# A change to a kernel

A Trainium2 kernel in raw Bass. Each change is traced through the code before it is run; then its result is given, and at the end why.

## The inputs

From the reference program:

~~~python
kernel_name = 'mk_gnn_preln_d1_gnn_r8_7dddfc'
_drawn_inputs = setup_inputs
def setup_inputs(seed: int=0):
    np.random.seed(seed)
    _w = jnp.asarray
    def _rec_inputs():
        import jax
        import jax.numpy as jnp
        _gk = jax.random.key(seed)
        x = -0.0003713 + 1 * jax.random.normal(jax.random.fold_in(_gk, 1), (6250, 256), jnp.float32)
        _s = jax.random.randint(jax.random.fold_in(_gk, 2), (50000,), 0, 6250, jnp.int32)
        _d = jax.random.randint(jax.random.fold_in(_gk, 3), (50000,), 0, 6250, jnp.int32)
        _loop = jnp.arange(6250, dtype=jnp.int32)
        src = jnp.concatenate([_s, _d, _loop])
        dst = jnp.concatenate([_d, _s, _loop])
        _o = jnp.argsort(dst, stable=True)
        src = src[_o]
        dst = dst[_o]
        return (x, src, dst)
    x, src, dst = _rec_inputs()
    def _L0_gnn_setup():
        import jax, jax.numpy as jnp
        import numpy as np
        N, E, D, K, L = (6250, 200000, 256, 4, 2)
        TAU = 1.0
        def _scatter_mean(src, row, num_segments):
            sums = jax.ops.segment_sum(src, row, num_segments=num_segments)
            cnt = jax.ops.segment_sum(jnp.ones((src.shape[0],), dtype=src.dtype), row, num_segments=num_segments)
            return sums / jnp.maximum(cnt, 1.0)[:, None]
        key = jax.random.key(seed)
        k1, k2, k3, k4, k5 = jax.random.split(key, 5)
        x = jax.random.normal(k1, (N, D), dtype=jnp.float32)
        edge_index = jax.random.randint(k2, (2, E), 0, N, dtype=jnp.int64)
        lim_w = float(np.sqrt(6.0 / (2 * D + D)))
        W = jax.random.uniform(k3, (L, K, 2 * D, D), minval=-lim_w, maxval=lim_w, dtype=jnp.float32)
        lim_e = float(np.sqrt(1.0 / D))
        envW = jax.random.uniform(k4, (L, D, K), minval=-lim_e, maxval=lim_e, dtype=jnp.float32)
        envb = jax.random.uniform(k5, (L, K), minval=-lim_e, maxval=lim_e, dtype=jnp.float32)
        return {'x': x, 'edge_index': edge_index, 'W': W, 'envW': envW, 'envb': envb}
    _L0_gnn_all = _L0_gnn_setup()
    _L0_gnn_in = {k: v for k, v in _L0_gnn_all.items() if k in ('W', 'envW', 'envb')}
    del _L0_gnn_all
    return {'x': x, 'src': src, 'dst': dst, 'L0_gnn_W': _L0_gnn_in['W'], 'L0_gnn_envW': _L0_gnn_in['envW'], 'L0_gnn_envb': _L0_gnn_in['envb']}
def setup_inputs(seed=0):
    import zlib
    import numpy as np
    out = dict(_drawn_inputs(seed))
    spreads = {}
    factors = {'L0_gnn_envb': 4.672}
    for name, (base, spread) in spreads.items():
        noise = np.random.default_rng([zlib.crc32(name.encode()), seed]).standard_normal(out[name].shape)
        drawn = base * np.exp(spread * noise) if base else spread * noise
        out[name] = jnp.asarray(drawn.astype(out[name].dtype))
    for name, factor in factors.items():
        out[name] = (out[name] * factor).astype(out[name].dtype)
    return out
~~~

## The kernel

This version passes the check below. Parts that the changes do not touch are left out, as marked.

~~~python
from contextlib import ExitStack
import concourse.bass as bass
from concourse import mybir
P = 128
ALU = mybir.AluOpType
ACT = mybir.ActivationFunctionType
AX = mybir.AxisListType
F32 = mybir.dt.float32
BF16 = mybir.dt.bfloat16
F16 = mybir.dt.float16
F32R = mybir.dt.float32r
I32 = mybir.dt.int32
I16 = mybir.dt.int16
U8 = mybir.dt.uint8
LN_EPS = 1e-5
NO_NODE = 1 << 20
FAR = 1 << 14
UT = 2
# ... lines 19 to 24 stand in the diff
HIGH_BITS = -(1 << 12)
STAGE = 4
def gnn_kernel(nc, x, src, dst, W, envW, envb, out):
    N, D = x.shape
    E = src.shape[0]
    L, K, D2, _ = W.shape
    DC = D // P
    CC = D2 // P
    NB = -(-N // P)
    TAIL = N - (NB - 1) * P
    R = (NB - 1) // (PER_ROUND + 1)
    SPARSE = R * PER_ROUND + 1
    DENSE = R
    R_ALL = (NB - 1) // PER_ROUND
    ORDER = PER_ROUND + 1
    assert SPARSE + DENSE == NB and L == 2 and TAIL < P and PER_ROUND == 3
    assert R_ALL * PER_ROUND + 1 == NB
    U = -(-E // (P * UT * RU)) * RU
# ... lines 43 to 46 left out
    CH = next(c for c in range(1, 99) if PAIRS % c == 0 and PAIRS // c <= P)
    PR = PAIRS // CH
    assert UT == 2 and RU % 2 == 0 and STREAM < (1 << LO_BITS) and NB * P < FAR < 1 << 15
    XG = -(-NB // LOAD)
    HALF = K * D // 2
    assert PAIRS <= HALF
    WPB = -(-P // WIN)
    WPAIRS = WPB // 2
    WINS = DENSE * WPB
    WC = next(c for c in range(1, 99) if DENSE % c == 0 and WINS // c <= P)
    WP = WINS // WC
    KEYS = NB * WIN
    assert WPB % 2 == 0 and sum(PAIRS_IN) == WPAIRS and len(PAIRS_IN) == PER_ROUND and 2 * KEYS <= 512
    assert WINS <= HALF and E >= P
    DIV = 1024 // WIN + 1
    assert all((b * DIV) >> 10 == b // WIN for b in range(P))
    ROW = 2 * D + 2
# ... lines 64 to 70 stand in the diff
    TT = RR + 1
    PN = TT + 1
    ctx = ExitStack()
    def sb(name, shape, dt=F32):
        return ctx.enter_context(nc.sbuf_tensor(name, shape, dt))
    def psum(name, shape):
        return ctx.enter_context(nc.psum_tensor(name, shape, F32))
    def sem(name):
        return ctx.enter_context(nc.semaphore(name))
    def take(eng, s, n=1):
        eng.wait_ge(s, n)
        eng.sem_inc(s, -n)
    with ctx:
        zp_dram = [nc.dram_tensor(f"zp{l}_dram", (NB * P, 2 * D), F32).ap() for l in range(L)]
        z1_dram = nc.dram_tensor("z1_dram", (NB * P, D), F32).ap()
        a_dram = nc.dram_tensor("a_dram", (DENSE, P, NB * P), U8).ap()
        src_dram = nc.dram_tensor("src_dram", (P, TILES), I32).ap()
# ... lines 88 to 129 left out
        s_x = [sem(f"x{g}_loaded") for g in range(XG)]
# ... lines 131 to 158 left out
        s_hst = [sem(f"h{g}_stored") for g in range(XG)]
# ... lines 160 to 168 left out
        s_keyfree = sem("keys_free")
        s_win = [sem(f"window_pair{p}_summed") for p in range(2)]
        s_wfree = [sem(f"window_pair{p}_free") for p in range(2)]
        s_evac = sem("window_pair_moved")
        s_ast = sem("counts_stored")
        s_ald = sem("counts_loaded")
# ... lines 175 to 200 left out
        s_zload = [sem(f"z1_parts{g}_loaded") for g in range(XG)]
# ... lines 202 to 210 left out
        with edge_ctx:
# ... lines 212 to 218 left out
            stats = ed("stats", [P, LOAD + 1, 6])
# ... lines 220 to 225 left out
            xs_two = ed("xs", [P, 2, LOAD, D])
# ... lines 227 to 230 left out
            win_edge = ed("win_edge", [P, DENSE, WPB])
# ... lines 232 to 253 left out
            assert 2 * NB <= D
            compared = ed("compared", [PR, CH, 2, WINS])
            spare = w_sb[:].rearrange("p c k o -> p (c k o)")
            high = spare[:, 0:LOAD * D].rearrange("p (t d) -> p t d", d=D)
            third = spare[:, LOAD * D:2 * LOAD * D].rearrange("p (t d) -> p t d", d=D)
            assert 2 * LOAD * D <= CC * K * D
# ... lines 260 to 270 left out
            def load_edges(eng, tile_i, array, first, signal):
                n = E - first
                full, rest = divmod(n, 2 * P)
                whole = min(full // PR, CH)
                eng.dma_start(tile_i[:, 0:whole, :], array[first:first + whole * PR * 2 * P].rearrange(
                    "(c p e) -> p c e", p=PR, e=2 * P)).then_inc(signal, 16)
                left = full - whole * PR
                if left:
                    a = first + whole * PR * 2 * P
                    eng.dma_start(tile_i[0:left, whole, :], array[a:a + left * 2 * P].rearrange(
                        "(p e) -> p e", e=2 * P)).then_inc(signal, 16)
                if rest:
                    a = first + full * 2 * P
                    eng.dma_start(tile_i[left:left + 1, whole, 0:rest], array[a:a + rest].rearrange(
                        "(o e) -> o e", o=1)).then_inc(signal, 16)
            def edge_dmas(first):
                full, rest = divmod(E - first, 2 * P)
                return 16 * (1 + (1 if full % PR else 0) + (1 if rest else 0))
            def xrange(g):
                return g * LOAD, min((g + 1) * LOAD, NB)
            def value(t):
                return rows_of(t // LOAD)[:, t % LOAD, :]
            with nc.Block() as block:
                @block.sync
                def _(sp):
# ... lines 296 to 316 left out
                    for g in range(XG):
                        a, b = xrange(g)
                        sp.wait_ge(s_low, g + 1)
                        if g + 3 < XG:
# ... lines 321 to 330 left out
                def _(pool):
                    last = CH - 1
                    nc.gpsimd.memset(src_i[:, last, :], 0).then_inc(s_pad, 1)
                    nc.gpsimd.memset(dst_i[:, last, :], NO_NODE).then_inc(s_pad, 1)
# ... lines 335 to 347 left out
                    nc.gpsimd.iota(win_edge[:], pattern=[[P, DENSE], [WIN, WPB]], base=SPARSE * P, channel_multiplier=0,
# ... lines 349 to 356 left out
                    nc.gpsimd.memset(nxt_i[:, last, :], NO_NODE + 1).then_inc(s_pad, 1)
# ... lines 358 to 371 left out
                    for g in range(EDGES_AT, XG):
                        low_part(g)
                    for g in range(XG):
                        pool.wait_ge(s_hst[g], 16)
                @block.vector
                def _(dve):
# ... lines 378 to 460 left out
                    def make_keys():
# ... lines 462 to 464 left out
                        assert 5 * WINS <= 2 * LOAD * D
# ... lines 466 to 482 left out
                    def make_plan():
# ... lines 484 to 509 left out
                        settle(nc.vector.tensor_scalar(plan[:, DM:DM + R_ALL + 2], round_no[:], float(DENSE - 1), None,
                                                       ALU.min))
                        settle(nc.vector.tensor_scalar(turns_f[:, 0:1], every, float(R_ALL - R), float(R), ALU.mult,
# ... lines 513 to 528 left out
                    for g in range(XG):
# ... lines 530 to 540 left out
                    take_high(XG - 1)
# ... lines 542 to 547 left out
                    dve.wait_ge(s_low, XG)
# ... lines 549 to 553 left out
                def _(act):
# ... lines 555 to 565 left out
                    for g in range(XG):
                        a, b = xrange(g)
                        act.wait_ge(s_norm, 2 * g + 2)
                        for t in range(a, b):
                            if t == b - 2 and g + 1 < XG:
# ... lines 571 to 575 left out
                    place_high(XG - 1)
# ... lines 577 to 626 left out
            return main_ctx.enter_context(nc.sbuf_tensor(name, shape, dt))
        STRAIGHT, PLACES = 9, 10
        EARLY = 8
        with main_ctx:
            ring = mb("ring", [P, RU, UT, ROW], F32R)
            onehot = mb("onehot", [P, PLACES, UT, P], F32R)
            counts_sb = mb("counts_sb", [P, NB, P], U8)
            win_lo = mb("win_lo", [P, 2 * max(PAIRS_IN), P], BF16)
            win_key = mb("win_key", [P, 2 * max(PAIRS_IN), KEYS], BF16)
            stage = mb("stage", [P, 2, STAGE, P], F32R)
            def rounds_of(eng):
                return eng.value_load(plan[0:1, RR:RR + 1], min_val=R, max_val=R_ALL)
            def turns_of(eng):
                units = eng.value_load(plan[0:1, TT:TT + 1], min_val=2 * RU, max_val=STREAM + RU - 1)
                return nc.s_assert_within(eng.snap(units // RU), 2, -(-STREAM // RU),
                                          skip_runtime_bounds_check_because="units + RU - 1 over RU")
            def sparse_block(eng, r, i):
# ... lines 644 to 652 stand in the diff
                return eng.value_load(plan[0:1, bass.ds(r + DM, 1)], min_val=0, max_val=DENSE - 1)
            def units_of(eng, blk):
                packed = eng.value_load(plan[0:1, bass.ds(blk + BP, 1)], min_val=1 << LO_BITS,
                                        max_val=(STREAM << LO_BITS) + STREAM)
                lo = nc.s_assert_within(eng.snap(packed % (1 << LO_BITS)), 0, STREAM - 1,
                                        skip_runtime_bounds_check_because="packed so")
                hi = nc.s_assert_within(eng.snap(packed >> LO_BITS), 1, STREAM,
                                        skip_runtime_bounds_check_because="packed so")
                return lo, hi
# ... lines 662 to 668 stand in the diff
                eng.dma_start(zp[:, a:b, 0:2 * D].bitcast(F32), zp_dram[1][a * P:b * P, :].rearrange(
                    "(t p) d -> p t d", p=P)).then_inc(s_zload[g], 16)
            with nc.Block() as block:
                @block.gpsimd
                def _(pool):
                    turns = turns_of(pool)
                    pool.wait_ge(s_srcst, 16)
                    nc.gpsimd.memset(ring[:, :, :, 2 * D:].bitcast(F32), 1.0).then_inc(s_ones, 1)
                    for l in range(L):
                        if l:
                            pool.wait_ge(s_z1[0], 1)
                        with pool.Fori(0, turns) as turn:
                            for k in range(RU):
                                if k % (RU // 2) == 0:
                                    take(pool, s_idx[l][k // (RU // 2)], 16)
                                take(pool, s_free[l])
                                for t in range(UT):
# ... lines 686 to 691 left out
                def _(sp):
                    for h in range(2):
                        sp.sem_inc(s_idx[0][h], 16)
# ... lines 695 to 697 left out
                    for l in range(L):
                        if l:
# ... lines 700 to 706 left out
                            for g in range(XG - 2):
                                reload_rows(sp, g)
                            sp.wait_ge(s_z1[1], 1)
                        with sp.Fori(0, turns) as turn:
                            after = sp.snap((turn + 1) % TURNS_ALL)
                            for k in range(RU):
                                sp.wait_ge(s_gath[l][k], turn * (16 * UT) + 16 * UT)
                                sp.sem_inc(s_landed[l], 1)
# ... lines 715 to 722 left out
                def _(dve):
# ... lines 724 to 728 left out
                    dve.sem_inc(s_mixfree[0], 1)
                    dve.sem_inc(s_mixfree[1], 1)
                    dve.sem_inc(s_lgfree, 1)
                    dve.sem_inc(s_keyfree, 2)
                    others_from = dve.alloc_register("others_from")
                    others_to = dve.alloc_register("others_to")
                    def compare(u, place, units=1):
                        first = dve.snap((u % U) * UT)
                        n = units * UT
                        return nc.vector.tensor_tensor(
                            onehot[:, place:place + units, :, :].rearrange("p u t n -> p (u t) n"),
                            nodes[:].unsqueeze(1).to_broadcast([P, n, P]),
                            dst_t[:, bass.ds(first, n)].unsqueeze(2).to_broadcast([P, n, P]),
# ... lines 742 to 749 left out
                    def compare_first(blk):
                        lo, hi = units_of(dve, blk)
                        n = dve.snap(hi - lo)
                        settle(nc.vector.tensor_scalar(nodes[:], node0[:], block_base[:, bass.ds(blk, 1)], None,
                                                       ALU.add))
                        compare(lo, 0).then_inc(s_ohset[0], 1)
                        with dve.If(n >= STRAIGHT):
                            compare(unit_no(lo + 1), 1, 2).then_inc(s_ohset[1], 1)
                        with dve.Else():
                            for i in range(1, 3):
                                with dve.If(n > i):
                                    compare(unit_no(lo + i), i)
                            dve.sem_inc(s_ohset[1], 1)
                    def compare_next(blk):
                        lo, hi = units_of(dve, blk)
                        n = dve.snap(hi - lo)
                        with dve.If(n >= STRAIGHT):
                            for i in range(3, STRAIGHT - 2, 2):
                                compare(unit_no(lo + i), i, 2).then_inc(s_ohset[(i + 1) // 2], 1)
                        with dve.Else():
                            for i in range(3, STRAIGHT - 1):
                                with dve.If(n > i):
                                    compare(unit_no(lo + i), i)
                            for i in range(3, STRAIGHT - 2, 2):
                                dve.sem_inc(s_ohset[(i + 1) // 2], 1)
                        with dve.If(n >= STRAIGHT):
                            with dve.If(n > STRAIGHT):
                                compare(unit_no(lo + STRAIGHT), STRAIGHT)
                            compare(unit_no(lo + STRAIGHT - 2), STRAIGHT - 2, 2).then_inc(s_ohset[4], 1)
                        with dve.Else():
                            compare(lo, 0).then_inc(s_ohset[4], 1)
                        dve.reg_mov(others_from, lo + PLACES)
                        dve.reg_mov(others_to, hi)
                    def window_keys(dn, g, i):
                        a, b = (0, 2) if i == 0 else (2, PAIRS_IN[g])
                        take(dve, s_keyfree)
                        w = nc.s_assert_within(dve.snap(dn * WPB + 2 * (PAIR_FROM[g] + a)), 0, WINS - 2 * (b - a),
                                               skip_runtime_bounds_check_because="windows of one block")
                        n = 2 * (b - a)
                        nc.vector.tensor_tensor(
                            win_lo[:, 2 * a:2 * b, :], lo16[:].unsqueeze(1).to_broadcast([P, n, P]),
                            lo_w[:, bass.ds(w, n)].unsqueeze(2).to_broadcast([P, n, P]), ALU.is_equal)
                        nc.vector.tensor_tensor(
                            win_key[:, 2 * a:2 * b, :], key16[:].unsqueeze(1).to_broadcast([P, n, KEYS]),
                            key_w[:, bass.ds(w, n)].unsqueeze(2).to_broadcast([P, n, KEYS]),
                            ALU.is_equal).then_inc(s_key[i], 1)
# ... lines 796 to 806 left out
                    def take_logits(l):
                        take(dve, s_logit)
                        settle(nc.vector.tensor_tensor(logits[:], lg_ps[:, 0:K], bias[:, l * K:(l + 1) * K], ALU.add))
                        dve.sem_inc(s_lgfree, 1)
# ... lines 811 to 815 left out
                    def combine_half(i):
# ... lines 817 to 828 left out
                        if i == 0:
                            dve.sem_inc(s_mixfree[0], 1)
                    def result():
                        take(dve, s_over)
                        dve.sem_inc(s_mixfree[1], 1)
                        take(dve, s_xin, 16)
                        take(dve, s_ofree)
                        nc.vector.scalar_tensor_tensor(out=z_out[:], in0=mix[:], scalar=0.0, in1=x_in,
                                                       op0=ALU.max, op1=ALU.add).then_inc(s_res, 1)
                    def split():
                        take(dve, s_hi)
                        settle(nc.vector.tensor_scalar(parts[:, 0:D].bitcast(I32), z_out[:].bitcast(I32), HIGH_BITS,
                                                       None, ALU.bitwise_and))
                        nc.vector.tensor_tensor(parts[:, D:2 * D], z_out[:], parts[:, 0:D],
                                                ALU.subtract).then_inc(s_lo, 1)
                    for l in range(L):
                        first = l == 0
# ... lines 846 to 856 stand in the diff
                            dn = dense_no(dve, r)
# ... lines 858 to 873 stand in the diff
                                    split()
                                if build:
# ... lines 876 to 885 stand in the diff
                                        compare_first(sparse_block(dve, more, 1))
                                combine_half(1)
                                if not first:
                                    result()
                            if first:
                                split()
                        take_logits(l)
                        take_weights()
                        combine_half(0)
                        combine_half(1)
                        if first:
                            split()
                        else:
                            result()
                @block.scalar
                def _(act):
                    rounds = rounds_of(act)
                    act.sem_inc(s_zfs, 16)
                    act.sem_inc(s_hls, 16)
                    act.sem_inc(s_out, 16)
                    for p in range(2):
                        act.sem_inc(s_wfree[p], 1)
                    act.sem_inc(s_sfree, 2)
                    def fill_stage(g):
                        take(act, s_sfree)
                        n = min(STAGE, NB - g * STAGE)
                        nc.scalar.activation(stage[:, g % 2, 0:n, :], counts_sb[:, g * STAGE:g * STAGE + n, :],
                                             ACT.Copy).then_inc(s_staged, 1)
# ... lines 914 to 919 stand in the diff
                            nc.scalar.activation(counts_sb[:, :, at:at + 2 * WIN].rearrange(
                                "p c (v n) -> p c v n", n=WIN), two, ACT.Copy).then_inc(s_evac, 1)
                        else:
                            nc.scalar.activation(counts_sb[:, :, at:at + WIN], two[:, :, 0, :],
                                                 ACT.Copy).then_inc(s_evac, 1)
                            nc.scalar.activation(counts_sb[:, :, at + WIN:P], two[:, :, 1, 0:P - at - WIN],
                                                 ACT.Copy).then_inc(s_evac, 1)
                            take(act, s_evac)
                        take(act, s_evac)
                        act.sem_inc(s_wfree[p], 1)
                    def store_counts(dn):
                        act.dma_start(a_dram[bass.ds(dn, 1), :, :].rearrange("o p e -> p (o e)"),
                                      counts_sb[:].rearrange("p c n -> p (c n)")).then_inc(s_ast, 16)
                    THIRD = -(-NB // 3)
                    def load_counts(dn, i):
                        a, b = i * THIRD, min((i + 1) * THIRD, NB)
                        act.dma_start(counts_sb[:, a:b, :].rearrange("p c n -> p (c n)"),
                                      a_dram[bass.ds(dn, 1), :, a * P:b * P].rearrange(
                                          "o p e -> p (o e)")).then_inc(s_ald, 16)
# ... lines 939 to 959 left out
                    def scale_z(l, par):
                        take(act, s_wts)
                        nc.scalar.activation(mix[:], z_in[:, par, :], ACT.Copy, scale=wts[:, K:K + 1]).then_inc(s_zs, 1)
                        if l == L - 1:
                            take(act, s_out, 16)
                            act.sem_inc(s_ofree, 1)
                    def begin(l):
                        if l < L - 1:
                            take(act, s_over)
                            act.sem_inc(s_mixfree[1], 1)
# ... lines 970 to 981 left out
                                whole = nc.s_assert_within(blk, 0, NB - 2,
                                                           skip_runtime_bounds_check_because="just compared")
                                act.dma_start(out[bass.ds(whole * P, P), :], z_out[:]).then_inc(s_out, 16)
                            with act.Else():
                                act.dma_start(out[(NB - 1) * P:N, :], z_out[0:TAIL, :]).then_inc(s_out, 16)
                    nc.scalar.activation(negmax[:], ones_col[:], ACT.Exp)
                    for l in range(L):
                        first = l == 0
                        if not first:
                            take(act, s_zfs, 16)
                            take(act, s_hls, 16)
                            act.sem_inc(s_z1[0], 1)
                            act.sem_inc(s_z1[1], 1)
                            fetch(sparse_block(act, act.snap(rounds * 0), 0), 0, "z")
                            for c in range(CC):
                                act.dma_start(w_sb[:, c, :, :], W[l, :, c * P:(c + 1) * P, :].rearrange(
# ... lines 998 to 1022 stand in the diff
                                copy_mean()
                                if dense:
                                    for g in range(4, 6):
                                        fill_stage(g)
                                if build and GROUP_AT[k] == 0:
                                    take(act, s_ast, 16)
                                exps()
                                if dense:
                                    for g in range(6, 8):
                                        fill_stage(g)
                                scale_z(l, k % 2)
                                if dense:
                                    for g in range(8, 10):
                                        fill_stage(g)
                                if first and k:
                                    finish(l, block_of(act, r, dn, k - 1))
                                if dense:
                                    for g in range(10, STAGES):
                                        fill_stage(g)
                                copy_z()
                                if build:
                                    for j in range(PAIRS_IN[GROUP_AT[k]]):
# ... lines 1045 to 1051 stand in the diff
                                        fill_stage(g)
                                begin(l)
                                if not first or k == ORDER - 1:
                                    finish(l, blk)
                                if first and k == 2:
                                    act.sem_inc(s_zkept, 1)
                        blk = sparse_block(act, rounds, 0)
                        if not first:
                            fetch(blk, 0, "x")
                        copy_mean()
                        exps()
                        scale_z(l, 0)
# ... lines 1064 to 1070 stand in the diff
                    def turn_z(l, par):
                        if l:
                            take(pe, s_zfetch[par], 16)
                        else:
                            take(pe, s_zin)
                        for c in range(DC):
                            mm = pe.transpose(turn_ps[:, 0, c, :], z_in[:, par, c * P:(c + 1) * P], ident[:])
                        mm.then_inc(s_turnz, 1)
                    def turn_mean():
                        take(pe, s_mean)
                        for c in range(DC):
                            mm = pe.transpose(turn_ps[:, 1, c, :], mean[:, c * P:(c + 1) * P], ident[:])
                        mm.then_inc(s_turnm, 1)
                    def header(blk):
                        lo, hi = units_of(pe, blk)
                        return {"lo": lo, "hi": hi, "n": pe.snap(hi - lo)}
                    def places(head):
                        head["at"] = [pe.snap((head["lo"] + i) % RU) for i in range(PLACES)]
                    def add(l, head, bank, place, at=None, frees="last"):
                        other = at is not None
# ... lines 1091 to 1094 left out
                        for t in range(UT):
# ... lines 1096 to 1099 left out
                            if frees == "last" and t == 0 and place:
# ... lines 1101 to 1115 left out
                        for i in range(1, STRAIGHT - 1):
                            with pe.If(head["n"] > i):
                                add(l, head, bank, i)
                    def more_units(l, head, bank):
                        with pe.If(head["n"] > STRAIGHT):
                            add(l, head, bank, STRAIGHT)
                            with pe.If(head["n"] > PLACES):
                                pe.matmul(agg_ps[:, bank, 2 * P + P:], ident[:], ident[:], start=False, stop=True,
                                          skip_group_check=True).then_inc(s_ohf, 1)
                                with pe.Fori(head["lo"] + PLACES, head["hi"]) as u:
                                    add(l, head, bank, PLACES - 1, pe.snap(unit_no(u) % RU))
                    def group_sum(l, g, bank):
                        take(pe, s_staged)
                        for i in range(min(STAGE, NB - g * STAGE)):
                            c = g * STAGE + i
                            pe.matmul(agg_ps[:, bank, 0:D + 2], stage[:, g % 2, i, :], zp[:, c, D:2 * D + 2],
                                      start=c == 0, stop=True, skip_group_check=True)
# ... lines 1133 to 1139 stand in the diff
                            take(pe, s_key[j // 2])
                        for v in range(2):
# ... lines 1142 to 1149 stand in the diff
                        for c in range(DC):
                            mm = pe.matmul(lg_ps[:, 0:K], turned_z[:, c, :], envw_sb[:, l, c, :], start=(c == 0),
                                           stop=(c == DC - 1))
                        mm.then_inc(s_logit, 1)
                        pe.wait_ge(s_w[l], 16 * CC)
                    PRODUCTS = [(0, 0, 0), (0, 0, 1), (1, 0, 0), (1, 0, 1), (0, 1, 0), (0, 1, 1), (1, 1, 0), (1, 1, 1)]
                    def product(q):
                        i, what, c = PRODUCTS[q]
                        if what == 0 and c == 0:
                            take(pe, s_mixfree[i])
                        w = w_sb[:, (1 - what) * DC + c, :, :].rearrange("p k o -> p (k o)")
                        mm = pe.matmul(mix_ps[i][:, :], (turned_z, turned_m)[what][:, c, :],
                                       w[:, i * HALF:(i + 1) * HALF], start=what == 0 and c == 0,
                                       stop=what == 1 and c == 1)
                        if what == 1 and c == 1:
                            mm.then_inc(s_half[i], 1)
                        return mm
                    def sparse_slot(l, r, k, dn, head):
                        bank, par = (k + 1) % 2, (k + 1) % 2
                        rest = head is not None
# ... lines 1170 to 1172 left out
                        if not rest:
                            head = header(block_of(pe, r, dn, k + 1))
# ... lines 1175 to 1193 left out
                                unit(l, head, bank, 4)
                                product(3)
                                unit(l, head, bank, 5)
                                unit(l, head, bank, 6)
                                take(pe, s_Tm)
                                product(4)
                                unit(l, head, bank, 7)
                                unit(l, head, bank, 8)
                                product(5)
                        with pe.Else():
                            few_units(l, head, bank)
                            product(2)
                            product(3)
                            take(pe, s_Tm)
                            product(4)
                            product(5)
                        more_units(l, head, bank)
# ... lines 1211 to 1225 stand in the diff
                            for g in range(XG):
                                pe.wait_ge(s_zload[g], 16)
                        product(0)
                        head = header(block_of(pe, r, dn, k + 2))
                        group_sum(l, 0, bank)
                        product(1)
                        places(head)
                        group_sum(l, 1, bank)
                        turn_mean()
                        product(2)
                        group_sum(l, 2, bank)
                        def units(a):
                            with pe.If(head["n"] >= STRAIGHT):
                                for i in range(a, a + 2):
                                    unit(l, head, 1 - bank, i)
                        units(0)
                        product(3)
# ... lines 1243 to 1248 left out
                        group_sum(l, 6, bank)
                        units(4)
                        product(5)
                        group_sum(l, 7, bank)
                        group_sum(l, 8, bank)
                        group_sum(l, 9, bank)
                        group_sum(l, 10, bank)
                        turn_z(l, par)
                        units(6)
                        for g in range(11, STAGES):
                            group_sum(l, g, bank)
                        product(6).then_inc(s_agg, 1)
                        product(7)
                        return head
                    pe.wait_ge(s_ones, 1)
                    for l in range(L):
                        first = l == 0
# ... lines 1266 to 1273 stand in the diff
                        take(pe, s_landed[l])
                        with pe.If(head["n"] >= STRAIGHT):
                            for i in range(STRAIGHT):
                                unit(l, head, 0, i)
                        with pe.Else():
                            few_units(l, head, 0)
# ... lines 1280 to 1291 stand in the diff
                        turn_mean()
                        product(2)
                        product(3)
                        take(pe, s_Tm)
                        for q in range(4, 8):
                            product(q)
_INS = ["x", "src", "dst", "L0_gnn_W", "L0_gnn_envW", "L0_gnn_envb"]
def kernel(**inputs):
    import numpy as np
    import concourse.bacc as bacc
    from concourse.bass_utils import run_bass_kernel_spmd
    nc = bacc.Bacc("TRN2", target_bir_lowering=False, num_devices=1)
    arrays, args = {}, []
    for name in _INS:
        a = np.ascontiguousarray(inputs[name])
        arrays[f"in_{name}"] = a
        args.append(nc.dram_tensor(f"in_{name}", a.shape, mybir.dt.from_np(a.dtype), kind="ExternalInput").ap())
# ... lines 1309 to 1312 left out
~~~

## The check

Each version is built for the chip and then run in the instruction-level simulator with its race detector on. The run must end, and the outputs must be finite and agree with the reference within bounds. A version can fail by a data race, a semaphore race, a deadlock, NaN or inf, wrong values, a read of memory that it has not written, or a refusal by the build. The simulator fills memory that was never written with NaN and refuses most reads of bytes that still belong to an earlier tile.

## Change 1, to the kernel above

~~~diff
--- before.py
+++ after.py
@@ -19,6 +19,7 @@
 RU = 12
 LOAD = 7
 PER_ROUND = 3
+DENSE_AT = 1
 WIN = 5
 PAIRS_IN = (5, 4, 4)
 LO_BITS = 15
@@ -64,7 +65,8 @@
     STAGES = -(-NB // STAGE)
     SLOTS = RU * UT
     assert STREAM << LO_BITS < 1 << 31
-    assert (XG - 2) * LOAD <= min((R - 1) * PER_ROUND + 2, NB - DENSE)
+    assert 1 <= DENSE_AT < PER_ROUND
+    assert (XG - 2) * LOAD <= min((R - 1) * PER_ROUND + DENSE_AT + 1, NB - DENSE)
     BP = 0
     DM = NB + 1
     RR = DM + R_ALL + 2
@@ -644,9 +646,9 @@
                 return nc.s_assert_within(eng.snap(r * PER_ROUND + i), 0, NB - 1,
                                           skip_runtime_bounds_check_because="rounds * blocks_per_round < NB")
             def block_of(eng, r, dn, k):
-                if k < PER_ROUND:
+                if k <= DENSE_AT:
                     return sparse_block(eng, r, k)
-                if k == PER_ROUND:
+                if k == DENSE_AT + 1:
                     return eng.snap(dn + SPARSE)
                 return sparse_block(eng, r, k - 1)
             def dense_no(eng, r):
@@ -662,7 +664,10 @@
             def unit_no(u):
                 return nc.s_assert_within(u, 0, STREAM - 1,
                                           skip_runtime_bounds_check_because="lo <= unit < hi <= stream")
-            GROUP_AT = {PER_ROUND: 0, 0: 1, 1: 2}
+            GROUP_AT = {(DENSE_AT + 1 + g) % ORDER: g for g in range(PER_ROUND)}
+            AHEAD = [g for g in range(PER_ROUND) if DENSE_AT + 1 + g < ORDER]
+            def build_at(k):
+                return GROUP_AT[k] if k in GROUP_AT else None
             PAIR_FROM = [sum(PAIRS_IN[:g]) for g in range(PER_ROUND + 1)]
             def reload_rows(eng, g):
                 a, b = xrange(g)
@@ -846,11 +851,15 @@
                         zero = dve.snap(rounds * 0)
                         if first:
                             keep_z(0, 0)
-                            window_keys(zero, 0, 0)
-                            window_keys(zero, 0, 1)
+                            window_keys(zero, AHEAD[0], 0)
+                            window_keys(zero, AHEAD[0], 1)
                         compare_first(sparse_block(dve, zero, 0))
                         compare_next(sparse_block(dve, zero, 0))
                         compare_rest()
+                        if first:
+                            for g in AHEAD[1:]:
+                                window_keys(zero, g, 0)
+                                window_keys(zero, g, 1)
                         take_mean(l, sparse_block(dve, zero, 0), 0)
                         compare_first(sparse_block(dve, zero, 1))
                         with dve.Fori(0, rounds) as r:
@@ -858,16 +867,16 @@
                             dn1 = dense_no(dve, r + 1)
                             for k in range(ORDER):
                                 build = first and k in GROUP_AT
-                                if k < PER_ROUND:
-                                    compare_next(sparse_block(dve, r, k + 1))
-                                if k != PER_ROUND - 1:
+                                if k != DENSE_AT + 1:
+                                    compare_next(sparse_block(dve, r, k + 1 if k <= DENSE_AT else k))
+                                if k != DENSE_AT:
                                     compare_rest()
                                 take_logits(l)
                                 if first:
                                     keep_z(block_of(dve, r, dn, k + 1), (k + 1) % 2)
                                 if build:
                                     g = GROUP_AT[k]
-                                    of = dn if g else dn1
+                                    of = dn1 if k > DENSE_AT else dn
                                     window_keys(of, g, 0)
                                 take_weights()
                                 if first and k:
@@ -876,10 +885,10 @@
                                     window_keys(of, g, 1)
                                 combine_half(0)
                                 take_mean(l, block_of(dve, r, dn, k + 1), (k + 1) % 2)
-                                if first and k == PER_ROUND - 1:
+                                if first and k == DENSE_AT:
                                     dve.sem_inc(s_zused, 1)
-                                if k < PER_ROUND - 1:
-                                    compare_first(sparse_block(dve, r, k + 2))
+                                if k < PER_ROUND and k != DENSE_AT:
+                                    compare_first(sparse_block(dve, r, k + 2 if k < DENSE_AT else k + 1))
                                 elif k == PER_ROUND:
                                     more = dve.snap(r + 1)
                                     with dve.If(more < rounds):
@@ -914,6 +923,8 @@
                     def move_pair(g, j):
                         p = j % 2
                         take(act, s_win[p])
+                        if j == PAIRS_IN[g] - 1:
+                            act.sem_inc(s_keyfree, 2)
                         at = 2 * WIN * (PAIR_FROM[g] + j)
                         two = win_ps[p][:, 0:2 * KEYS].rearrange("p (v c n) -> p c v n", v=2, n=WIN)
                         if at + 2 * WIN <= P:
@@ -998,25 +1009,25 @@
                                     "k p o -> p k o")).then_inc(s_w[l], 16)
                             for g in range(XG - 2, XG):
                                 reload_rows(act, g)
-                            load_counts(0, 0)
+                            for i in AHEAD:
+                                load_counts(0, i)
                         copy_z()
                         if first:
-                            for j in range(PAIRS_IN[0]):
-                                move_pair(0, j)
+                            for g in AHEAD:
+                                for j in range(PAIRS_IN[g]):
+                                    move_pair(g, j)
                         with act.Fori(0, rounds) as r:
                             dn = dense_no(act, r)
                             dn1 = dense_no(act, r + 1)
                             for k in range(ORDER):
                                 blk = block_of(act, r, dn, k)
-                                dense = k == PER_ROUND - 1
+                                dense = k == DENSE_AT
                                 build = first and k in GROUP_AT
                                 if not first:
                                     fetch(block_of(act, r, dn, k + 1), (k + 1) % 2, "z")
                                     fetch(blk, 0, "x")
-                                    if k < 2:
-                                        load_counts(dn, k + 1)
-                                    elif not dense:
-                                        load_counts(dn1, 0)
+                                    if build_at(k) is not None:
+                                        load_counts(dn1 if k > DENSE_AT else dn, build_at(k))
                                 if dense:
                                     for g in range(2, 4):
                                         fill_stage(g)
@@ -1045,7 +1056,7 @@
                                         move_pair(GROUP_AT[k], j)
                                     if GROUP_AT[k] == PER_ROUND - 1:
                                         store_counts(dn)
-                                if k == PER_ROUND - 2:
+                                if k == DENSE_AT - 1:
                                     if not first:
                                         take(act, s_ald, 3 * 16)
                                     for g in range(2):
@@ -1064,7 +1075,7 @@
                         begin(l)
                         finish(l, blk)
                     act.wait_ge(s_out, 16)
-                    take(act, s_ald, 16)
+                    take(act, s_ald, len(AHEAD) * 16)
                 @block.tensor
                 def _(pe):
                     rounds = rounds_of(pe)
@@ -1133,7 +1144,7 @@
                             mm = pe.matmul(agg_ps[:, bank, 0:D], stage[:, g % 2, i, :], zp[:, c, 0:D],
                                            start=False, stop=True, skip_group_check=True)
                         mm.then_inc(s_sfree, 1)
-                    def window_pair(j, last):
+                    def window_pair(j):
                         p = j % 2
                         take(pe, s_wfree[p])
                         if j == 0 or j == 2:
@@ -1142,8 +1153,6 @@
                             mm = pe.matmul(win_ps[p][:, v * KEYS:(v + 1) * KEYS], win_lo[:, 2 * j + v, :],
                                            win_key[:, 2 * j + v, :], start=True, stop=True, skip_group_check=True)
                         mm.then_inc(s_win[p], 1)
-                        if last:
-                            pe.sem_inc(s_keyfree, 2)
                     def logits_of(l):
                         take(pe, s_Tz)
                         take(pe, s_lgfree)
@@ -1211,15 +1220,15 @@
                         turn_z(l, par)
                         pairs = PAIRS_IN[GROUP_AT[k]] if build else 0
                         for j in range(min(pairs, 2)):
-                            window_pair(j, False)
+                            window_pair(j)
                         product(6).then_inc(s_agg, 1)
                         for j in range(2, min(pairs, 4)):
-                            window_pair(j, j == pairs - 1)
+                            window_pair(j)
                         product(7)
                         for j in range(4, pairs):
-                            window_pair(j, j == pairs - 1)
+                            window_pair(j)
                     def dense_slot(l, r, dn):
-                        k = PER_ROUND - 1
+                        k = DENSE_AT
                         bank, par = (k + 1) % 2, (k + 1) % 2
                         logits_of(l)
                         if l:
@@ -1266,8 +1275,8 @@
                         pe.sem_inc(s_free[l], RU)
                         turn_z(l, 0)
                         if first:
-                            for j in range(PAIRS_IN[0]):
-                                window_pair(j, j == PAIRS_IN[0] - 1)
+                            for j in range(PAIRS_IN[AHEAD[0]]):
+                                window_pair(j)
                         zero = pe.snap(rounds * 0)
                         head = header(sparse_block(pe, zero, 0))
                         places(head)
@@ -1280,12 +1289,18 @@
                         more_units(l, head, 0)
                         pe.matmul(agg_ps[:, 0, 2 * P + P:], ident[:], ident[:], start=False, stop=True,
                                   skip_group_check=True).then_inc(s_agg, 1)
+                        if first:
+                            for g in AHEAD[1:]:
+                                for j in range(PAIRS_IN[g]):
+                                    window_pair(j)
                         with pe.Fori(0, rounds) as r:
                             dn = dense_no(pe, r)
-                            for k in range(PER_ROUND - 1):
+                            for k in range(DENSE_AT):
                                 sparse_slot(l, r, k, dn, None)
                             head = dense_slot(l, r, dn)
-                            sparse_slot(l, r, PER_ROUND, dn, head)
+                            sparse_slot(l, r, DENSE_AT + 1, dn, head)
+                            for k in range(DENSE_AT + 2, ORDER):
+                                sparse_slot(l, r, k, dn, None)
                         logits_of(l)
                         product(0)
                         product(1)
~~~

### Trace

1. The hunks in order, with N=6250, NB=49, TAIL=106, PER_ROUND=3, ORDER=4, R=12, SPARSE=37, DENSE=12, R_ALL=16, XG=7, WPB=26.
   - `DENSE_AT = 1` is added. The bound on `(XG - 2) * LOAD` is rewritten.
   - `block_of` puts the dense block at index 2.
   - `GROUP_AT`, `AHEAD` and `build_at` set where the count groups are built.
   - DVE prologue: `window_keys` for more groups. DVE loop: placement of `compare_next`, `compare_rest`, `compare_first`, `of` and `s_zused`.
   - `move_pair`: ACT now increments `s_keyfree`.
   - ACT prologue and loop: `load_counts`, `move_pair`, the dense slot and `fill_stage`. At the end `s_ald` is taken by 32.
   - PE: `window_pair` loses its increment, `dense_slot` uses k=1, the prologue builds extra pairs, and the slot order changes.

2. Constants. `GROUP_AT = {2:0, 3:1, 0:2}` and `AHEAD = [0, 1]`. The assert gives 35 <= min(11*3+2, 37) = 35, so it holds. The old dense slot was k=2 and is now k=1. `block_of` gives 3r, 3r+1, 37+dn, 3r+2, 3r+3 for k=0..4. Sparse blocks keep ascending order, so the gather ring still sees its stream in order.

3. PE slots. Slot 0 sums 3r+1 into bank 1. `dense_slot` has k=1, bank 0, par 0. Its `head` is `block_of(k + 2)` = 3r+2, summed ahead into `1 - bank` = 1. `sparse_slot(2, head)` has bank (2+1)%2 = 1, the same bank. Slot 3 sums 3r+3 into bank 0, and that block's mean is turned in slot 0 of the next round. Can the dense `start=c == 0` matmul overwrite an unread bank 0? In round 0, bank 0 holds block 0, whose mean is turned in slot 0 before the dense slot. The early units into bank 1 come after `turn_mean()`, whose `take(pe, s_mean)` covers the block of slot 0. Both close. Parity alternates over four slots, so `z_in` halves still match.

4. DVE one-hot sequence. Prologue: first, next and rest of block 0, then first(1).
   - k=0: next(1), rest(1), first(2).
   - k=1: next(2), no rest, no first.
   - k=2: no next, rest(2), first(3) by `k + 1`.
   - k=3: next(3) by `else k`, rest(3), then first(1) of round r+1, whose block 0 is this block 3.
   Each block gets first, next and rest exactly once. The deferred rest sits at k=2, where PE runs `more_units` for the head it was handed. In the last round `more < rounds` suppresses the extra first. The sequence closes.

5. Window groups, right data? The prologue builds groups 0 and 1 of dense 0. Slot 0 builds group 2 with `of = dn` and then runs `store_counts(dn)`. Slots 2 and 3 build groups 0 and 1 with dn1. Fills 0 and 1 run at the end of slot 0, after group 2 is moved, and the rest run in slot 1. Group 0 of dn1 is moved in slot 2, after all fills. The last round looks up `dense_no(rounds)`, and `plan[:, DM:DM + R_ALL + 2]` covers index 16. With dn at most 11, the largest window start is 11*26 + 2*(9+2) = 308, and 4 windows end at 312 = WINS. In bounds.

6. Does the store still finish before `counts_sb` is overwritten? It is issued in slot 0. ACT takes `s_ast` by 16 where `GROUP_AT[k] == 0`, slot 2, before that slot's `move_pair`. One store and one take per round, and nothing is stored in the prologue. This closes.

7. `s_keyfree` ownership. DVE gives itself 2 and takes one per `window_keys`. ACT adds 2 after `take(act, s_win[p])` of the last pair. `s_win` is attached to the matmul itself; the Trainium skill's TensorE page states that matmuls complete in program order, so all reads of `win_lo` and `win_key` are done. That pair also needed `s_key[1]`, produced after both takes of its group, so ACT's increment cannot meet an earlier group's wait. The rewrite of `s_key[0]` follows PE's take of it through the same chain. Ordered.

8. Can the later release deadlock? In the prologue DVE writes group 0's keys, compares block 0, then waits in `window_keys(zero, 1, 0)`. PE runs five pairs before block 0. ACT runs `copy_z()` and moves those five, which needs only `turn_z` and the pairs' `s_win`, and releases 2. PE finishes block 0 with one-hots DVE wrote before its wait, increments `s_agg`, and waits on `s_key[0]`, which DVE then supplies. `take_mean` follows, and the `s_agg` that it takes needs nothing later from DVE. Middle trip: slot 0's keys wait on ACT's last move of slot 3, which precedes `begin` and `finish` there and depends only on DVE work of slot 3. Slot 2 to slot 3 is the same. Group 0's odd pair count leaves the next j=0 on p=0, guarded by `s_wfree[0]`. No cycle appears.

9. Layer 1 loads. The prologue issues thirds 0 and 1 (32). Slot 0 issues third 2 and at its end takes 48. Slots 2 and 3 issue 32 for dn1. Every take is of the full total outstanding, so no partial increment of 16 passes it. The remainder of 32 is taken at the end by `len(AHEAD) * 16`. Third 2, blocks 34 to 48, is loaded before `fill_stage(0)` by that take.

10. Does `load_counts(dn1, 0)` in slot 2 overwrite counts that ACT is still reading? Queue issue alone would not order this. The dense slot's `finish(l, blk)` has its wait in left-out lines, but it stores `z_out`, which DVE's `result()` makes after the second half's product. That product follows every `group_sum`, each behind `s_staged`. The old slot 3 had the same chain; now slots 2, 3 and 0 all stand behind it. The first loads of layer 1 follow the `s_evac` takes of layer 0's last moves and the `s_ast` take of the last store.

11. `s_zused` moves to k=1, while ACT still signals `s_zkept` at literal k=2. Is that stale? The last dense slot's `take_mean` follows all dense reads of `zp`. By then DVE has kept blocks through 33+1 = 34, 35 rows, exactly the first five load groups that SP reloads. Later `keep_z` calls read 35 and 36, in group 5, which ACT reloads. At k=2 ACT's `finish(l, block_of(..., 1))` issues block 3r+1 = 34, as before; k=2 equals DENSE_AT+1. SP's waits are in left-out, unchanged lines, and the number of increments per round is unchanged. PE's `s_zload` waits stand in the dense slot, so its arriving one slot sooner is safe.

12. Stages. Fills 0 and 1 in slot 0 meet `s_sfree` of 2; 13 stages are filled and 13 summed per round. No buffer, dtype or operand shape changes, so the build meets no new operand form, and the new names are defined before use.

13. Weighing: no count, bank or block index came out wrong. The riskiest new access is the rewrite of `win_lo` and `win_key` for group 1 in the DVE prologue. It is closed by `take(act, s_win[p])` followed by `act.sem_inc(s_keyfree, 2)`. Some doubt remains over SP's left-out waits on `s_zused` and `s_zkept`. The forecast is a pass.

Verdict before the run: it passes the check (chance of passing: 86 in 100).

### Result

The version passed the check. It also gave the right result on a Trainium2 chip.

## Why change 1 passed

A near version failed with a data race:

~~~text
RaceCondition: Single-core race (core 0)
WRITE(win_lo) without proper synchronization with prior op READ(win_lo) which is PE instruction #67, but this WRITE is only synchronized with PE instructions through #66.
Prior Instruction I-4909 :  PE Matmult out=[dt.float32@win1_ps_set:[[512, 128], [1, 245]]] in=[dt.bfloat16@win_key_set+1470:[[2450, 128], [1, 245]], dt.bfloat16@win_lo_set+768:[[1280, 128], [1, 128]]] start_tensor_calc=True stop_tensor_calc=True tile_size=(128, 128) tile_position=(0, 0) 
[cut]
~~~

From that version to this one (the hunks that bear on the fault; 3 others are left out):

~~~diff
--- before.py
+++ after.py
@@ -924,4 +924,6 @@
                         p = j % 2
                         take(act, s_win[p])
+                        if j == PAIRS_IN[g] - 1:
+                            act.sem_inc(s_keyfree, 2)
                         at = 2 * WIN * (PAIR_FROM[g] + j)
                         two = win_ps[p][:, 0:2 * KEYS].rearrange("p (v c n) -> p c v n", v=2, n=WIN)
@@ -1152,6 +1154,4 @@
                                            win_key[:, 2 * j + v, :], start=True, stop=True, skip_group_check=True)
                         mm.then_inc(s_win[p], 1)
-                        if last:
-                            pe.sem_inc(s_keyfree, 2)
                     def logits_of(l):
                         take(pe, s_Tz)
@@ -1277,5 +1277,5 @@
                         if first:
                             for j in range(PAIRS_IN[AHEAD[0]]):
-                                window_pair(j, j == PAIRS_IN[AHEAD[0]] - 1)
+                                window_pair(j)
                         zero = pe.snap(rounds * 0)
                         head = header(sparse_block(pe, zero, 0))
~~~

The easiest place to break is the new DVE prologue. It calls `window_keys` for group 0 and then for group 1 (`for g in AHEAD[1:]`) before any `take_mean` or `take_logits`, so only `take(dve, s_keyfree)` guards the second rewrite of `win_lo`.

In the near version that semaphore came from `pe.sem_inc(s_keyfree, 2)`. By the Trainium skill's PSUM page, such a sequencer increment waits only for dispatch of earlier matmuls, not their completion.

The message fits. `win_lo_set+768` is 768/128 = window 6, so j=3, v=0, on `win1`. With five pairs, PE's `take(pe, s_wfree[p])` for j=4 proves only that j=2 finished, likely #66. The j=3 reads, from #67 on, stay uncovered. The writer is likely group 1's second `window_keys` call, windows 4 to 7.

Now ACT increments after `take(act, s_win[p])` of the last pair. `s_win` is attached to the matmul, and the TensorE page has matmuls complete in program order.

The kernel before the change had the same `pe.sem_inc`. There every later `window_keys` stood behind `take_logits`, whose `take(dve, s_logit)` waits for a matmul issued after the pairs.

The trace in hindsight. Step 7 decided it: it traced `s_keyfree` to ACT's take of `s_win`, attached to the last pair's matmul. Step 13 rightly named the group 1 rewrite in the DVE prologue as the riskiest access. The trace did not say why a PE increment would fail in that place; the near run supplies that. Steps 10 and 11 rested partly on left-out lines: the waits in `finish`, the body of `keep_z`, and SP's waits on `s_zused` and `s_zkept`. The simulator pass settles those doubts for the checked run, and the separate chip run gave the right result. No run shows the near version on a chip: not run.

To carry over. When a change moves a buffer rewrite ahead of the waits that used to stand before it, check that its remaining semaphore is raised by the completion of the last reading matmul or of a later one, or by an engine that waited for that completion, and not by a sequencer `sem_inc` on PE with no such wait and no drain before it.
